# Attention query preparation: resized rings and buffers, a longer pipeline lead, and new load and swap semaphores

A Trainium2 kernel in raw Bass, reviewed for correctness before it was run.

## The reference

~~~python
import numpy as np
import jax
import jax.numpy as jnp
def _softmax(x, axis=-1):
    return jax.nn.softmax(x, axis=axis)
def _gelu(x):
    return jax.nn.gelu(x, approximate=True)
def _silu(x):
    return jax.nn.silu(x)
def _sigmoid(x):
    return jax.nn.sigmoid(x)
def _layernorm(x, axis=-1, eps=1e-05):
    m = jnp.mean(x, axis=axis, keepdims=True)
    v = jnp.var(x, axis=axis, keepdims=True)
    return (x - m) / jnp.sqrt(v + eps)
def _scatter_add(tgt, idx, src, axis=0):
    return tgt.at[idx].add(src)
def _segment_sum(src, seg, n):
    return jax.ops.segment_sum(src, seg, n)
kernel_name = 'mk_adaln_d1_jaxref_r8_e971c3'
def setup_inputs(seed: int=0):
    np.random.seed(seed)
    _w = jnp.asarray
    def _L0_attn_setup():
        import jax, jax.numpy as jnp
        import numpy as np
        B, S, HID = (1, 256, 256)
        H = 16
        Q_LORA, KV_LORA = (96, 64)
        D_NOPE, D_ROPE, D_V = (128, 64, 128)
        D_QK = D_NOPE + D_ROPE
        THETA = 10000.0
        EPS = 1e-06
        def _rms_norm(x, w, eps=EPS):
            var = jnp.mean(x * x, axis=-1, keepdims=True)
            return x * jax.lax.rsqrt(var + eps) * w
        def _rotate_half(x):
            x1 = x[..., ::2]
            x2 = x[..., 1::2]
            return jnp.stack((-x2, x1), axis=-1).reshape(x.shape)
        def _rope_cache(seq_len, dim, theta=THETA):
            inv_freq = 1.0 / theta ** (jnp.arange(0, dim, 2, dtype=jnp.float32) / dim)
            pos = jnp.arange(seq_len, dtype=jnp.float32)
            freqs = jnp.outer(pos, inv_freq)
            emb = jnp.concatenate((freqs, freqs), -1)
            return (jnp.cos(emb), jnp.sin(emb))
        def _apply_rope(x, cos, sin):
            cos = cos[None, None]
            sin = sin[None, None]
            return x * cos + _rotate_half(x) * sin
        key = jax.random.key(seed)
        ks = jax.random.split(key, 8)
        s = lambda fin: 1.0 / np.sqrt(fin)
        return {'x': jax.random.normal(ks[0], (B, S, HID), jnp.float32), 'w_qa': jax.random.normal(ks[1], (HID, Q_LORA), jnp.float32) * s(HID), 'q_a_norm_w': jnp.ones((Q_LORA,), jnp.float32), 'w_qb': jax.random.normal(ks[2], (Q_LORA, H * D_QK), jnp.float32) * s(Q_LORA), 'w_kva': jax.random.normal(ks[3], (HID, KV_LORA + D_ROPE), jnp.float32) * s(HID), 'kv_a_norm_w': jnp.ones((KV_LORA,), jnp.float32), 'w_kvb': jax.random.normal(ks[4], (KV_LORA, H * (D_NOPE + D_V)), jnp.float32) * s(KV_LORA), 'w_o': jax.random.normal(ks[5], (H * D_V, HID), jnp.float32) * s(H * D_V)}
    _L0_attn_in = _L0_attn_setup()
    def _L0_ffn_setup():
        import jax, jax.numpy as jnp
        import numpy as np
        B, S, D = (4, 256, 256)
        E, K, M = (8, 2, 128)
        key = jax.random.key(seed)
        k0, k1, k2, k3, k4 = jax.random.split(key, 5)
        d_scale = D ** (-0.5)
        m_scale = M ** (-0.5)
        return {'x': jax.random.normal(k0, (B, S, D), jnp.float32), 'w_gate': jax.random.normal(k1, (D, E), jnp.float32) * d_scale, 'wi_0': jax.random.normal(k2, (E, D, M), jnp.float32) * d_scale, 'wi_1': jax.random.normal(k3, (E, D, M), jnp.float32) * d_scale, 'wo': jax.random.normal(k4, (E, M, D), jnp.float32) * m_scale}
    _L0_ffn_in = _L0_ffn_setup()
    _L0_c = _w((lambda *s: np.random.randn(*s).astype(np.float32) * 0.05)(1, 256))
    _L0_wmod = _w((lambda *s: np.random.randn(*s).astype(np.float32) * 0.05)(256, 6 * 256) * 256 ** (-0.5))
    _d = {'L0_attn_x': _L0_attn_in['x'], 'L0_attn_w_qa': _L0_attn_in['w_qa'], 'L0_attn_q_a_norm_w': _L0_attn_in['q_a_norm_w'], 'L0_attn_w_qb': _L0_attn_in['w_qb'], 'L0_attn_w_kva': _L0_attn_in['w_kva'], 'L0_attn_kv_a_norm_w': _L0_attn_in['kv_a_norm_w'], 'L0_attn_w_kvb': _L0_attn_in['w_kvb'], 'L0_attn_w_o': _L0_attn_in['w_o'], 'L0_ffn_w_gate': _L0_ffn_in['w_gate'], 'L0_ffn_wi_0': _L0_ffn_in['wi_0'], 'L0_ffn_wi_1': _L0_ffn_in['wi_1'], 'L0_ffn_wo': _L0_ffn_in['wo'], 'L0_c': _L0_c, 'L0_wmod': _L0_wmod}
    _x0 = _d['L0_attn_x']
    _d['L0_attn_x'] = jax.random.normal(jax.random.fold_in(jax.random.key(seed), 1), (1, 2048, 256), dtype=_x0.dtype)
    del _x0
    return _d
def reference(L0_attn_x, L0_attn_w_qa, L0_attn_q_a_norm_w, L0_attn_w_qb, L0_attn_w_kva, L0_attn_kv_a_norm_w, L0_attn_w_kvb, L0_attn_w_o, L0_ffn_w_gate, L0_ffn_wi_0, L0_ffn_wi_1, L0_ffn_wo, L0_c, L0_wmod):
    def _L0_attn_ref(x, w_qa, q_a_norm_w, w_qb, w_kva, kv_a_norm_w, w_kvb, w_o):
        import jax, jax.numpy as jnp
        import numpy as np
        B, S, HID = (1, 256, 256)
        H = 16
        Q_LORA, KV_LORA = (96, 64)
        D_NOPE, D_ROPE, D_V = (128, 64, 128)
        D_QK = D_NOPE + D_ROPE
        THETA = 10000.0
        EPS = 1e-06
        def _rms_norm(x, w, eps=EPS):
            var = jnp.mean(x * x, axis=-1, keepdims=True)
            return x * jax.lax.rsqrt(var + eps) * w
        def _rotate_half(x):
            x1 = x[..., ::2]
            x2 = x[..., 1::2]
            return jnp.stack((-x2, x1), axis=-1).reshape(x.shape)
        def _rope_cache(seq_len, dim, theta=THETA):
            inv_freq = 1.0 / theta ** (jnp.arange(0, dim, 2, dtype=jnp.float32) / dim)
            pos = jnp.arange(seq_len, dtype=jnp.float32)
            freqs = jnp.outer(pos, inv_freq)
            emb = jnp.concatenate((freqs, freqs), -1)
            return (jnp.cos(emb), jnp.sin(emb))
        def _apply_rope(x, cos, sin):
            cos = cos[None, None]
            sin = sin[None, None]
            return x * cos + _rotate_half(x) * sin
        b, seq, _ = x.shape
        q = _rms_norm(x @ w_qa, q_a_norm_w) @ w_qb
        q = q.reshape(b, seq, H, D_QK).transpose(0, 2, 1, 3)
        q_nope, q_rope = (q[..., :D_NOPE], q[..., D_NOPE:])
        kv = x @ w_kva
        c_kv, k_rope = (kv[..., :KV_LORA], kv[..., KV_LORA:])
        kv_up = _rms_norm(c_kv, kv_a_norm_w) @ w_kvb
        kv_up = kv_up.reshape(b, seq, H, D_NOPE + D_V).transpose(0, 2, 1, 3)
        k_nope, v = (kv_up[..., :D_NOPE], kv_up[..., D_NOPE:])
        cos, sin = _rope_cache(seq, D_ROPE)
        q_rope = _apply_rope(q_rope, cos, sin)
        k_rope = _apply_rope(k_rope[:, None], cos, sin)
        k_rope = jnp.broadcast_to(k_rope, (b, H, seq, D_ROPE))
        q_full = jnp.concatenate((q_nope, q_rope), -1)
        k_full = jnp.concatenate((k_nope, k_rope), -1)
        scale = 1.0 / np.sqrt(D_QK)
        scores = jnp.einsum('bhsd,bhtd->bhst', q_full, k_full) * scale
        mask = jnp.tril(jnp.ones((seq, seq), bool))
        scores = jnp.where(mask[None, None], scores, jnp.finfo(scores.dtype).min)
        attn = jax.nn.softmax(scores, axis=-1)
        out = jnp.einsum('bhst,bhtd->bhsd', attn, v)
        out = out.transpose(0, 2, 1, 3).reshape(b, seq, H * D_V)
        return out @ w_o
    def _L0_ffn_ref(x, w_gate, wi_0, wi_1, wo):
        import jax, jax.numpy as jnp
        import numpy as np
        B, S, D = (4, 256, 256)
        E, K, M = (8, 2, 128)
        b, s, d = x.shape
        e = w_gate.shape[1]
        xf = x.reshape(-1, d)
        logits = jnp.dot(xf, w_gate)
        top_logits, top_idx = jax.lax.top_k(logits, K)
        weights = jax.nn.softmax(top_logits, axis=-1)
        flat_idx = top_idx.reshape(-1)
        sort_order = jnp.argsort(flat_idx)
        token_ids = sort_order // K
        sorted_x = jnp.take(xf, token_ids, axis=0)
        group_sizes = jnp.bincount(flat_idx, length=E).astype(jnp.int32)
        h0 = jax.lax.ragged_dot(sorted_x, wi_0, group_sizes)
        h1 = jax.lax.ragged_dot(sorted_x, wi_1, group_sizes)
        inter = jax.nn.silu(h0) * h1
        out_sorted = jax.lax.ragged_dot(inter, wo, group_sizes)
        unsort = jnp.argsort(sort_order)
        out = jnp.take(out_sorted, unsort, axis=0).reshape(-1, K, d)
        out = jnp.einsum('tkd,tk->td', out, weights)
        return out.reshape(b, s, d)
    x = L0_attn_x
    mod = (_silu(L0_c) @ L0_wmod).reshape(L0_c.shape[0], 6, 1, -1)
    sa, ca, ga, sb, cb, gb = (mod[:, 0], mod[:, 1], mod[:, 2], mod[:, 3], mod[:, 4], mod[:, 5])
    ga = (2 * (ga >= 0) - 1) * jnp.maximum(jnp.abs(ga), 0.25)
    gb = (2 * (gb >= 0) - 1) * jnp.maximum(jnp.abs(gb), 0.25)
    h = _layernorm(x, axis=-1) * (1 + ca) + sa
    x = x + ga * _L0_attn_ref(h, L0_attn_w_qa, L0_attn_q_a_norm_w, L0_attn_w_qb, L0_attn_w_kva, L0_attn_kv_a_norm_w, L0_attn_w_kvb, L0_attn_w_o)
    h = _layernorm(x, axis=-1) * (1 + cb) + sb
    x = x + gb * _L0_ffn_ref(h, L0_ffn_w_gate, L0_ffn_wi_0, L0_ffn_wi_1, L0_ffn_wo)
    return x
_drawn_inputs = setup_inputs
def setup_inputs(seed=0):
    import zlib
    import numpy as np
    out = dict(_drawn_inputs(seed))
    spreads = {'L0_attn_q_a_norm_w': (1.0, 0.6), 'L0_attn_kv_a_norm_w': (1.0, 0.6)}
    factors = {}
    for name, (base, spread) in spreads.items():
        noise = np.random.default_rng([zlib.crc32(name.encode()), seed]).standard_normal(out[name].shape)
        drawn = base * np.exp(spread * noise) if base else spread * noise
        out[name] = jnp.asarray(drawn.astype(out[name].dtype))
    for name, factor in factors.items():
        out[name] = (out[name] * factor).astype(out[name].dtype)
    return out
~~~

## The kernel before

This version passed the check below.

Parts that the change does not touch are left out, as marked.

~~~python
import itertools
import math
from contextlib import ExitStack
import numpy as np
import concourse.bass as bass
import concourse.mybir as mybir
F32 = mybir.dt.float32
F32R = mybir.dt.float32r
BF16 = mybir.dt.bfloat16
F16 = mybir.dt.float16
U32 = mybir.dt.uint32
ACT = mybir.ActivationFunctionType
ALU = mybir.AluOpType
AXX = mybir.AxisListType.X
P = 128
S, D = 2048, 256
H, QL, KVL = 16, 96, 64
DN, DR, DV = 128, 64, 128
E, M = 8, 128
NT = S // P
NP = H // 2
KD = D // P
BT = 4
NB = NT // BT
BW = BT * P
MASK_AT = BW - P
SCALE = 1.0 / math.sqrt(DN + DR)
LN_EPS, RMS_EPS = 1e-5, 1e-6
MASKED = -1.0e30
LOWEST = -3.0e38
P_SCALE = 1024.0
NG = NT // BT
PAIRS = [(hp, g) for hp in range(NP) for g in ((3, 1, 2, 0) if hp else (0, 1, 2, 3))]
ITEMS = [(hp, g, h) for hp, g in PAIRS for h in range(2)]
NI = len(ITEMS)
UNITS = []
FIRST_UNIT = []
for _k, (_, _g, _) in enumerate(ITEMS):
    FIRST_UNIT.append(len(UNITS))
    UNITS += [(_k, 2 * _n, None) for _n in range(2 * _g)] + [(_k, BT * _g, 0), (_k, BT * _g + 2, 2)]
NU = len(UNITS)
FIRST_UNIT.append(NU)
CHUNKS = [(_k, _t, _c, BT if _c < _g else _t + 1) for _k, (_, _g, _) in enumerate(ITEMS) for _t in range(BT) for _c in range(_g + 1)]
NC = len(CHUNKS)
FIRST_CHUNK = [2 * u for u in FIRST_UNIT]
PT_RING, SHIFTS, Q_SLOTS, MAXIMA = 4, 4, 3, 4
AHEAD, PREP_AHEAD = 5, 6
CHUNK_ROUND = [0] * NC
for _c in reversed(range(NC)):
    _due = FIRST_UNIT[CHUNKS[_c][0]] - AHEAD
    _most = 3 if _c < FIRST_CHUNK[6] else 2
    CHUNK_ROUND[_c] = _due if _c + _most >= NC else min(_due, CHUNK_ROUND[_c + 1], CHUNK_ROUND[_c + _most] - 1)
SHIFT_ROUND = [FIRST_UNIT[i] - 3 for i in range(NI)]
PREP_ROUND = [0] * len(PAIRS)
for _p in reversed(range(len(PAIRS))):
    PREP_ROUND[_p] = min([CHUNK_ROUND[FIRST_CHUNK[2 * _p]] - PREP_AHEAD] + [r - 4 for r in PREP_ROUND[_p + 1:_p + 2]])
ROUNDS = range(PREP_ROUND[0], NU + 2)
CHUNKS_AT = {r: [] for r in ROUNDS}
for _c, _r in enumerate(CHUNK_ROUND):
    CHUNKS_AT[_r].append(_c)
def chunks_at(r, half):
    n = (len(CHUNKS_AT[r]) + 1) // 2
    return CHUNKS_AT[r][n:] if half else CHUNKS_AT[r][:n]
SHIFT_AT = {r: i for i, r in enumerate(SHIFT_ROUND)}
PREP_AT = {r + n: (p, n) for p, r in enumerate(PREP_ROUND) for n in range(4)}
ITEM_MAX_AT = {FIRST_UNIT[i] - AHEAD: i for i in range(NI)}
assert len(SHIFT_AT) == len(ITEM_MAX_AT) == NI and len(PREP_AT) == 4 * len(PAIRS)
WORK_ORDER = []
for _r in ROUNDS:
    WORK_ORDER += [("max", c) for c in CHUNKS_AT[_r]]
    WORK_ORDER += [("shift", SHIFT_AT[_r])] if _r in SHIFT_AT else []
    WORK_ORDER += [("q", *PREP_AT[_r])] if _r in PREP_AT and PREP_AT[_r][1] < 2 else []
WORK = {w: n for n, w in enumerate(WORK_ORDER)}
def seen_by(n):
    use = WORK_ORDER[n]
    return {"max": {"v": 1}, "shift": {"a": 1}, "q": {"v": 3} if use[-1] == 0 else {"a": 2}}[use[0]]
SEEN = {e: [0, *itertools.accumulate(seen_by(n).get(e, 0) for n in range(len(WORK_ORDER)))] for e in "av"}
def live(u, half):
    d = UNITS[u][2]
    return 0 if d is None else (d + half) * P
def seed_on_vector(u):
    return UNITS[u][2] == 2
OPS = [0, *itertools.accumulate(1 if d is None else 2 for _, _, d in UNITS)]
SEEDS = {e: [0, *itertools.accumulate(seed_on_vector(u) == (e == "v") for u in range(NU))] for e in "av"}
def adaln_block_kernel(nc, x, w_qa, q_norm, w_qb, w_kva, kv_norm, w_kvb, w_o, w_gate, wi_0, wi_1, wo, c, wmod,
                       cos_t, sin_t, cos_k, sin_k, out):
    stack = ExitStack()
    def sb(scope, name, shape, dt=F32):
        return scope.enter_context(nc.sbuf_tensor(name, shape, dt))
    def sem(name):
        return stack.enter_context(nc.semaphore(name))
    with stack:
        pair0, pair1 = (stack.enter_context(nc.psum_tensor(f"pair{n}", [P, 2, BW], F32)) for n in range(2))
        bank = [pair[:, half, :] for pair in (pair0, pair1) for half in range(2)]
        bank += [stack.enter_context(nc.psum_tensor(f"bank{n}", [P, BW], F32)) for n in range(4, 8)]
# ... lines 96 to 112 left out
        wq_dram = nc.dram_tensor("wq_parts", (2, NP, QL, 2 * P), F32, kind="Internal").ap()
# ... lines 114 to 117 left out
def prepare(nc, sb, sem, k):
# ... lines 119 to 122 left out
    with ExitStack() as own:
# ... lines 124 to 180 left out
        def product_of(n):
            return bank[6][0:QL, :] if n == 2 else bank[6 + n][:, :]
        def abs_view(w, g, hd):
            at = P + hd * KVL
            return w[:, 4 * g:4 * g + 4, at:at + KVL], bank[g][0:QL, :].rearrange(
                "p (j two n) -> p j two n", two=2, n=KVL)[:, :, hd, :]
        with nc.Block() as block:
            @block.sync
            def _(sp):
# ... lines 190 to 196 left out
                sp.dma_start(wov, k["w_o"].rearrange("(h p) n -> p h n", p=P)).then_inc(ld_o, 16)
                sp.wait_ge(wqh_ok, 4 + len(moves))
                sp.wait_ge(wql_ok, 4 + len(moves))
                for part, w in enumerate((wq_hi, wq_lo)):
                    raw = w[:, :, :].bitcast(F32)
                    sp.dma_start(wq_dram[part, 0:NP].rearrange("g p n -> p g n"), raw).then_inc(wq_out, 16)
                sp.wait_ge(wq_out, 32)
            @block.gpsimd
            def _(pool):
# ... lines 206 to 218 left out
                for b in range(NB):
# ... lines 220 to 224 left out
                    pool.tensor_tensor(out=kk[:, :, KVL:KVL + DR], in0=kk[:, :, KVL:KVL + DR], in1=krot[:, :, :],
                                       op=ALU.add).then_inc(kk_ok, 1)
                    pool.wait_ge(kk_a, b * (3 * BT) + 3 * BT)
                    vb = values[:, bass.ds(b * BT, BT), :]
# ... lines 229 to 233 left out
            def _(act):
# ... lines 235 to 241 left out
                for n, (kind, g) in enumerate(groups):
                    if n % 2 == 0:
                        act.wait_ge(wt_mm, n + 1)
                        to, of = group_out(kind, g)
                        act.activation(to, of, ACT.Copy).then_inc(wt_a, 1)
                act.wait_ge(wscaled, 2)
                for at, of in moves:
                    act.activation(half_cols(wq_hi, at), of, ACT.Copy).then_inc(wqh_ok, 1)
                for g in range(2):
                    act.wait_ge(abs_mm, g + 1)
                    for hd in range(2):
                        to, of = abs_view(wq_hi, g, hd)
                        act.activation(to, of, ACT.Copy).then_inc(wqh_ok, 1)
                act.wait_ge(mod_ok, 2)
                def normed(b):
# ... lines 257 to 260 left out
                def turn(b, last):
# ... lines 262 to 268 left out
                    for t in range(BT):
                        of = bank[2 + t][:, :]
                        act.wait_ge(kk_v, b * (3 * BT) + 3 * t + 3)
                        act.activation(qn[:, t, :], of[:, 0:QL], ACT.Copy, scale=rms[:, t, 0:1]).then_inc(kk_a, 1)
                        for at in (0, KVL + DR):
                            act.activation(kk[:, t, at:at + KVL], of[:, QL:QL + KVL], ACT.Copy,
# ... lines 275 to 277 left out
                    for n, (hi, _) in enumerate(kt):
                        act.wait_ge(kk_mm, b * 3 + n + 1)
                        act.activation(block_of(hi, n, b), product_of(n), ACT.Copy).then_inc(hi_ok, 1)
                normed(0)
                for b in range(NB - 1):
# ... lines 283 to 285 left out
            def _(dve):
# ... lines 287 to 294 left out
                for n, (kind, g) in enumerate(groups):
                    if n % 2 == 1:
                        dve.wait_ge(wt_mm, n + 1)
                        to, of = group_out(kind, g)
                        dve.tensor_copy(to, of).then_inc(wt_v, 1)
                dve.wait_ge(ld_x, 16)
                for t in range(NT):
# ... lines 302 to 305 left out
                dve.wait_ge(mv_ok, NT)
                dve.tensor_scalar(rstd[:, :], mv[:, :, 1], LN_EPS, None, ALU.add).then_inc(var_ok, 1)
                for n, (at, of) in enumerate(moves):
                    dve.wait_ge(wqh_ok, n + 1)
                    dve.tensor_tensor(out=half_cols(wq_lo, at), in0=of, in1=half_cols(wq_hi, at).bitcast(F32),
                                      op=ALU.subtract).then_inc(wql_ok, 1)
                for g in range(2):
                    for hd in range(2):
                        dve.wait_ge(wqh_ok, len(moves) + 2 * g + 2)
                        to, of = abs_view(wq_lo, g, hd)
                        hi, _ = abs_view(wq_hi, g, hd)
                        dve.tensor_tensor(out=to, in0=of, in1=hi.bitcast(F32), op=ALU.subtract).then_inc(wql_ok, 1)
                dve.wait_ge(mod_mm, 1)
                dve.tensor_copy(modc[:, :, :], bank[6][:, 0:4 * KD].rearrange("p (j k) -> p j k", k=KD)).then_inc(mod_ok, 1)
                dve.wait_ge(mod_ok, 1)
                odd_rows = modc[:, :, :].rearrange("p (a two) k -> p a two k", two=2)[:, :, 1, :]
                dve.tensor_scalar(odd_rows, odd_rows, 1.0, None, ALU.add).then_inc(mod_ok, 1)
                dve.wait_ge(mod_mm, 2)
                raw = bank[7][:, :]
# ... lines 325 to 332 left out
                dve.wait_ge(gate_parts, 4)
                dve.scalar_tensor_tensor(out=both, in0=both, scalar=-1.0, in1=size[:, :], op0=ALU.add, op1=ALU.mult).then_inc(gate_ok, 1)
                dve.wait_ge(gate_ok, 1)
                for n in range(NP // 2):
# ... lines 337 to 345 left out
                def turn(b, last):
# ... lines 347 to 350 left out
                    dve.wait_ge(ms_ok, b * 2 * BT + 2 * BT)
                    dve.tensor_scalar(rms[:, :, :], ms[:, :, :], RMS_EPS, None, ALU.add).then_inc(mse_ok, 1)
                    for t in range(BT):
                        rope = bank[2 + t][:, QL + KVL:QL + KVL + DR]
# ... lines 355 to 357 left out
                        to = kk[:, t, KVL:KVL + DR].rearrange("p (e i) -> p i e", e=2)
                        dve.tensor_tensor(out=to, in0=swapped, in1=by_cos, op=ALU.mult).then_inc(kk_v, 1)
                        to = krot[:, t, :].rearrange("p (e i) -> p i e", e=2)
                        for e in range(2):
# ... lines 362 to 373 left out
            def _(pe):
# ... lines 375 to 408 left out
                for n in range(NP // 2):
# ... lines 410 to 413 left out
                    last.then_inc(vo_mm, 1)
                pe.wait_ge(wql_ok, 4 + len(moves))
                pe.wait_ge(vo_ok, NP // 2)
                pe.wait_ge(ld_a, 32)
# ... lines 418 to 423 left out
                def turn(b, last_turn):
# ... lines 425 to 433 left out
                    pe.wait_ge(kk_a, b * (3 * BT) + 3 * BT)
                    for n, at in enumerate((0, KVL)):
                        pe.wait_ge(lo_ok, b * 3 + 3)
                        for t in range(BT):
                            last = pe.transpose(bank[6 + n][:, t * P:t * P + P], kk[:, t, at:at + P], ident[:, :])
                        last.then_inc(kk_mm, 1)
                    pe.wait_ge(lo_ok, b * 3 + (3 + 1))
                    for t in range(BT):
                        last = pe.transpose(bank[6][0:QL, t * P:t * P + P], qn[:, t, :], ident[:, :])
                    last.then_inc(kk_mm, 1)
                flip(0)
                for b in range(NB - 1):
                    turn(b, False)
                turn(NB - 1, True)
def attend(nc, sb, sem, k):
    bank, lat, ident, wq_dram, values = k["bank"], k["lat"], k["ident"], k["wq_dram"], k["values"]
    ident16, mask16 = k["ident16"], k["mask16"]
    kt_hi, kt_lo = (k["kt_a_hi"], k["kt_b_hi"]), (k["kt_a_lo"], k["kt_b_lo"])
    ql = (k["ql_hi"], k["ql_lo"])
    s_pair = [k["pair0"], k["pair1"]]
    o_bank, work_bank = bank[4], bank[5:8]
    with ExitStack() as own:
        wq = [sb(own, f"wq_pair_{p}", [QL, 2 * P], F32R) for p in ("hi", "lo")]
        turn_by = sb(own, "turn_by", [P, 2, 2, BW])
        q_hi = sb(own, "q_hi", [P, Q_SLOTS, 2, BW], F32R)
        q_lo = sb(own, "q_lo", [P, Q_SLOTS, 2, BW], F32R)
        qf = sb(own, "qf", [P, 2, BW])
        by_sin = sb(own, "by_sin", [P, BW])
        swapped = sb(own, "swapped", [P, BW])
        sign = sb(own, "sign", [P, 1])
        pt = sb(own, "pt", [P, PT_RING, 2, BW])
        pt_lo = sb(own, "pt_lo", [P, PT_RING, 2, BW], F16)
        shift = sb(own, "shift", [P, SHIFTS, BW])
        mx = k["gates"][:, 0, 0:MAXIMA * BT * NG].rearrange("p (m t g) -> p m t g", t=BT, g=NG)
        nmx = sb(own, "nmx", [P, 2, BT])
        spread = sb(own, "spread", [P, 2, BT, P], F32R)
        ones_r = sb(own, "ones_r", [P, P], F32R)
        wq_in = sem("wq_in")
        turn_in = [sem(f"turn_in_{n}") for n in range(2)]
        q_sum = sem("q_sum")
        q_swapped = sem("q_swapped")
        sign_ok = sem("sign_ok")
        q_hi_ok = sem("q_hi_ok")
        q_lo_ok = sem("q_lo_ok")
        opened = sem("opened")
        consts_ok = sem("consts_ok")
        work_done = sem("work_done")
        work_seen = {e: sem(f"work_seen_{e}") for e in "av"}
        item_max = sem("item_max")
        spread_ok = sem("spread_ok")
        seeded = {e: sem(f"seeded_{e}") for e in "av"}
        s_done = sem("s_done")
        exp_done = sem("exp_done")
        low_ok = sem("low_ok")
        pv_done = sem("pv_done")
        o_seen = sem("o_seen")
        def wait_seen(eng, n):
            for e in seen_by(n):
                eng.wait_ge(work_seen[e], SEEN[e][n + 1])
        def work_of(n):
            return work_bank[n % 3]
        ROT, PLAIN = (slice(DR, P), slice(0, DR)), (slice(0, DR), slice(DR, P))
        with nc.Block() as block:
            @block.sync
            def _(sp):
                def loads(p):
                    hp, g = PAIRS[p]
                    if p == 0 or hp != PAIRS[p - 1][0]:
                        if p > 0:
                            sp.wait_ge(work_done, WORK[("q", p - 1, 1)] + 1)
                        for part in range(2):
                            sp.dma_start(wq[part][:, :].bitcast(F32), wq_dram[part, hp]).then_inc(wq_in, 16)
                    if p > 1:
                        wait_seen(sp, WORK[("q", p - 2, 0)])
                    for n, name in enumerate(("cos_t", "sin_t")):
                        of = k[name].rearrange("(i e) (j g p) -> e i j g p", e=2, j=BT, g=NG)[:, :, :, g, :]
                        for half in range(2):
                            for e in range(2):
                                at = half * DR + e * (DR // 2)
                                sp.dma_start(turn_by[at:at + DR // 2, p % 2, n, :].rearrange("d (j p) -> d j p", j=BT),
                                             of[(e + n) % 2]).then_inc(turn_in[p % 2], 16)
                def swap(p):
                    wait_seen(sp, WORK[("q", p, 0)])
                    if p > 0:
                        sp.wait_ge(q_sum, 2 * p)
                    for at in range(0, P, DR // 2):
                        sp.dma_start(swapped[at:at + DR // 2, :], by_sin[at ^ (DR // 2):(at ^ (DR // 2)) + DR // 2, :]).then_inc(q_swapped, 16)
                loads(0)
                for p in range(len(PAIRS)):
                    if p + 1 < len(PAIRS):
                        loads(p + 1)
                    swap(p)
                sp.wait_ge(q_swapped, 64 * len(PAIRS))
                sp.wait_ge(wq_in, 32 * NP)
                for n in range(2):
                    sp.wait_ge(turn_in[n], 128 * (len(PAIRS) // 2))
            @block.gpsimd
            def _(pool):
                pool.memset(ones_r[:, :].bitcast(F32), 1.0).then_inc(consts_ok, 1)
                def query_sum(p, r):
                    if r >= 0:
                        pool.wait_ge(low_ok, OPS[r + 1])
                    pool.wait_ge(q_swapped, 64 * p + 64)
                    for hd in range(2):
                        pool.tensor_tensor(out=qf[ROT[hd], hd, :], in0=swapped[ROT[hd], :], in1=qf[ROT[hd], hd, :],
                                           op=ALU.add).then_inc(q_sum, 1)
                        pool.wait_ge(q_sum, 2 * p + hd + 1)
                def query_low(p):
                    for hd in range(2):
                        pool.wait_ge(q_hi_ok, 2 * p + hd + 1)
                        pool.tensor_tensor(out=q_lo[:, p % Q_SLOTS, hd, :], in0=qf[:, hd, :],
                                           in1=q_hi[:, p % Q_SLOTS, hd, :].bitcast(F32), op=ALU.subtract).then_inc(q_lo_ok, 1)
                def low_parts(u):
                    at = u % PT_RING
                    if UNITS[u][2] is None:
                        pool.wait_ge(exp_done, OPS[u + 1])
                        full = pt[:, at].rearrange("p a n -> p (a n)")
                        pool.tensor_tensor(out=pt_lo[:, at].rearrange("p a n -> p (a n)"), in0=full, in1=cut(full),
                                           op=ALU.subtract).then_inc(low_ok, 1)
                    else:
                        for half in range(2):
                            pool.wait_ge(exp_done, OPS[u] + 1 + half)
                            full = pt[:, at, half, live(u, half):]
                            pool.tensor_tensor(out=pt_lo[:, at, half, live(u, half):], in0=full, in1=cut(full),
                                               op=ALU.subtract).then_inc(low_ok, 1)
                for r in ROUNDS:
                    if 0 <= r < NU:
                        low_parts(r)
                    p, part = PREP_AT.get(r, (0, 4))
                    if part == 2:
                        query_sum(p, r)
                    if part == 3:
                        query_low(p)
            @block.scalar
            def _(act):
                def query_plain(p):
                    n = WORK[("q", p, 1)]
                    if p > 0:
                        act.wait_ge(q_lo_ok, 2 * p)
                    act.wait_ge(work_done, n + 1)
                    for hd in range(2):
                        act.activation(qf[PLAIN[hd], hd, :], work_of(n)[PLAIN[hd], :], ACT.Copy).then_inc(work_seen["a"], 1)
                def query_high(p):
                    if p >= Q_SLOTS:
                        act.wait_ge(s_done, 2 * FIRST_UNIT[2 * (p - Q_SLOTS) + 2])
                    wait_seen(act, WORK[("q", p, 1)])
                    act.wait_ge(q_sum, 2 * p + 2)
                    for hd in range(2):
                        act.activation(q_hi[:, p % Q_SLOTS, hd, :], qf[:, hd, :], ACT.Copy).then_inc(q_hi_ok, 1)
                def shift_rows(item):
                    n = WORK[("shift", item)]
                    act.wait_ge(work_done, n + 1)
                    if item >= SHIFTS:
                        act.wait_ge(seeded["v"], item - SHIFTS + 1)
                    act.activation(shift[:, item % SHIFTS, :], work_of(n)[:, :], ACT.Copy,
                                   bias=math.log(P_SCALE)).then_inc(work_seen["a"], 1)
                def seed(u):
                    item = UNITS[u][0]
                    if u == FIRST_UNIT[item]:
                        wait_seen(act, WORK[("shift", item)])
                    if u >= 2:
                        act.wait_ge(exp_done, OPS[u - 1])
                    else:
                        act.wait_ge(opened, 1)
                    act.activation(s_pair[u % 2][:, :, :], shift[:, item % SHIFTS:item % SHIFTS + 1, :].to_broadcast([P, 2, BW]),
                                   ACT.Copy).then_inc(seeded["a"], 1)
                def exponentials(u):
                    at = u % PT_RING
                    if u >= PT_RING:
                        act.wait_ge(pv_done, u - PT_RING + 1)
                    if UNITS[u][2] is None:
                        act.wait_ge(s_done, 2 * u + 2)
                        act.activation(pt[:, at], s_pair[u % 2][:, :, :], ACT.Exp).then_inc(exp_done, 1)
                    else:
                        for half in range(2):
                            act.wait_ge(s_done, 2 * u + 1 + half)
                            act.activation(pt[:, at, half, live(u, half):], s_pair[u % 2][:, half, live(u, half):],
                                           ACT.Exp).then_inc(exp_done, 1)
                for r in ROUNDS:
                    if 0 <= r < NU:
                        exponentials(r)
                    if r in SHIFT_AT:
                        shift_rows(SHIFT_AT[r])
                    if 0 <= r + 2 < NU and not seed_on_vector(r + 2):
                        seed(r + 2)
                    p, part = PREP_AT.get(r, (0, 4))
                    if part == 1:
                        query_plain(p)
                    if part == 3:
                        query_high(p)
            @block.vector
            def _(dve):
                def query_turn(p):
                    n = WORK[("q", p, 0)]
                    if p > 0:
                        dve.wait_ge(q_lo_ok, 2 * p)
                        dve.wait_ge(q_swapped, 64 * p)
                    else:
                        dve.wait_ge(sign_ok, 3)
                    dve.wait_ge(turn_in[p % 2], 128 * (p // 2 + 1))
                    dve.wait_ge(work_done, n + 1)
                    dve.scalar_tensor_tensor(out=by_sin[:, :], in0=work_of(n)[:, :], scalar=sign[:, :], in1=turn_by[:, p % 2, 1, :],
                                             op0=ALU.mult, op1=ALU.mult).then_inc(work_seen["v"], 1)
                    for hd in range(2):
                        dve.tensor_tensor(out=qf[ROT[hd], hd, :], in0=work_of(n)[ROT[hd], :], in1=turn_by[ROT[hd], p % 2, 0, :],
                                          op=ALU.mult).then_inc(work_seen["v"], 1)
                def maximum(c):
                    item, t, part, n = CHUNKS[c]
                    w = WORK[("max", c)]
                    dve.wait_ge(work_done, w + 1)
                    of, to = work_of(w)[:, 0:n * P], mx[:, item % MAXIMA, t, part:part + 1]
                    if part == ITEMS[item][1]:
                        dve.tensor_tensor_reduce(out=of, in0=of, in1=mask16[:, BW - n * P:], scale=1.0, scalar=LOWEST, op0=ALU.add,
                                                 op1=ALU.max, accum_out=to).then_inc(work_seen["v"], 1)
                    else:
                        dve.tensor_reduce(out=to, in_=of, axis=AXX, op=ALU.max).then_inc(work_seen["v"], 1)
                def item_shift(item):
                    g = ITEMS[item][1]
                    wait_seen(dve, WORK[("max", FIRST_CHUNK[item + 1] - 1)])
                    dve.tensor_reduce(out=nmx[:, item % 2, :], in_=mx[:, item % MAXIMA, :, 0:g + 1], axis=AXX, op=ALU.max,
                                      negate=True).then_inc(item_max, 1)
                    dve.wait_ge(item_max, item + 1)
                    if item > 1:
                        dve.wait_ge(work_done, WORK[("shift", item - 2)] + 1)
                    dve.tensor_tensor(out=spread[:, item % 2], in0=ident[:, :].unsqueeze(1).to_broadcast([P, BT, P]),
                                      in1=nmx[:, item % 2, :].unsqueeze(2).to_broadcast([P, BT, P]),
                                      op=ALU.mult).then_inc(spread_ok, 1)
                def seed(u):
                    item = UNITS[u][0]
                    dve.wait_ge(exp_done, OPS[u - 1])
                    wait_seen(dve, WORK[("shift", item)])
                    dve.tensor_copy(s_pair[u % 2][:, :, 2 * P:],
                                    shift[:, item % SHIFTS:item % SHIFTS + 1, 2 * P:].to_broadcast([P, 2, 2 * P])).then_inc(seeded["v"], 1)
                def evacuate(u):
                    item, _, d = UNITS[u]
# ... lines 669 to 671 left out
                    dve.tensor_copy(lat[:, BT * g:BT * g + BT, head * (KVL + 1):head * (KVL + 1) + KVL + 1],
                                    o_bank[:, 0:BT * (KVL + 1)].rearrange("p (t n) -> p t n", t=BT)).then_inc(o_seen, 1)
                dve.memset(sign[:, :], 1.0).then_inc(sign_ok, 1)
                dve.wait_ge(sign_ok, 1)
                for at in (DR // 2, DR + DR // 2):
                    dve.memset(sign[at:at + DR // 2, :], -1.0).then_inc(sign_ok, 1)
                for r in ROUNDS:
                    for c in CHUNKS_AT[r]:
# ... lines 680 to 690 left out
            def _(pe):
                def query_products(p, part):
                    hp, g = PAIRS[p]
                    n = WORK[("q", p, part)]
                    if part == 0:
                        loads = 1 + sum(a[0] != b[0] for a, b in zip(PAIRS[:p], PAIRS[1:p + 1]))
                        pe.wait_ge(wq_in, 32 * loads)
                    if n >= 3:
                        wait_seen(pe, n - 3)
                    w = [wq[a][:, part * P:part * P + P] for a in range(2)]
                    x = [ql[a][:, g * BW:g * BW + BW] for a in range(2)]
                    for m, (a, b) in enumerate(((0, 0), (0, 1), (1, 0))):
                        last = pe.matmul(work_of(n)[:, :], w[a], x[b], start=(m == 0), stop=(m == 2))
                    last.then_inc(work_done, 1)
                def maximum(c):
                    item, t, part, n = CHUNKS[c]
# ... lines 707 to 709 left out
                    if c == FIRST_CHUNK[item]:
                        pe.wait_ge(q_hi_ok, item + 1)
                    cols = max(n * P, 2 * P)
                    q = q_hi[:, item // 2 % Q_SLOTS, h, t * P:t * P + P]
                    pe.matmul(work_of(w)[:, 0:cols], q, kt_hi[h][:, part * BW:part * BW + cols], start=True,
                              stop=True).then_inc(work_done, 1)
                def shift_rows(item):
                    n = WORK[("shift", item)]
                    wait_seen(pe, n - 3)
                    pe.wait_ge(spread_ok, item + 1)
                    pe.matmul(work_of(n)[:, :], ones_r[:, :], spread[:, item % 2].rearrange("p t n -> p (t n)"), start=True,
                              stop=True).then_inc(work_done, 1)
                def scores(u, half):
                    item, j, d = UNITS[u]
                    h = ITEMS[item][2]
                    if half == 0:
# ... lines 726 to 731 left out
                        if u == FIRST_UNIT[item]:
                            pe.wait_ge(q_lo_ok, item + 1)
                    at = min(live(u, half), 2 * P)
                    to = s_pair[u % 2][:, half, at:]
# ... lines 736 to 740 left out
                def weigh(u):
# ... lines 742 to 745 left out
                    for half in range(2):
                        pe.wait_ge(low_ok, OPS[u + 1] - (0 if d is None or half else 1))
                        for t in range(0 if d is None else d + half, BT):
                            to = o_bank[:, t * (KVL + 1):t * (KVL + 1) + KVL + 1]
# ... lines 750 to 778 left out
def experts(nc, sb, sem, k):
# ... lines 780 to 783 left out
    with ExitStack() as own:
# ... lines 785 to 851 left out
        PASSES = ((0, 0), (0, 1), (1, 0))
        front_tile = {e: e for e in range(BT)}
        NORM_AT = BT
        with nc.Block() as block:
            @block.sync
            def _(sp):
                sp.dma_start(xs[:, :, :], k["x"].rearrange("a (t p) d -> p (a t) d", p=P)).then_inc(dma["x2_in"], 16)
                for i, (n, kd) in enumerate(pieces):
# ... lines 860 to 862 left out
                    if i >= len(stage):
                        sp.wait_ge(w_lo, 2 + i - len(stage))
                    sp.dma_start(stage[i % len(stage)], k[f"wi_{n}"].rearrange("e (k p) m -> k p e m", p=P)[kd]).then_inc(wi_in[i], 16)
                sp.dma_start(wg[:, :, :], k["w_gate"].rearrange("(k p) e -> p k e", p=P)).then_inc(dma["wg_in"], 16)
                rows = k["out"].rearrange("a (t p) d -> p (a t) d", p=P)
# ... lines 868 to 902 left out
            def _(act):
                def flip_high(f, t, first=False):
# ... lines 905 to 908 left out
                    for half in range(2):
                        act.wait_ge(flipped, f * (2 * BT) + (4 + 2 * t + half + 1))
                        act.activation(lat_slot(t, first)[0][:, 4 * half:4 * half + 4, :].rearrange("p j n -> p (j n)"),
                                       front_bank[half][:, :], ACT.Copy).then_inc(lath_ok, 1)
                def normed(f):
                    for kd in range(KD):
# ... lines 915 to 917 left out
                def normed_high(f):
                    act.wait_ge(ht2_ok, f * KD + KD)
                    for kd in range(KD):
                        act.activation(ht_hi[:, kd, :], ht[:, kd, :], ACT.Copy).then_inc(hth_ok, 1)
                def expert_silu(b, e):
                    act.wait_ge(up_mm, b * E + (e + 1))
                    act.wait_ge(inl_ok, b * E + (e + 1))
                    act.activation(silu[:, e % 2, :], up_bank[e % 2][0][:, :], ACT.Silu).then_inc(silu_ok, 1)
                def expert_high(b, e):
                    act.wait_ge(inner_ok, b * E + (2 + e + 1))
                    act.wait_ge(down_mm, b * (BT * E) + BT * (e + 1))
                    act.activation(inner_hi[:, e % 2, :], inner[:, e % 2, :], ACT.Copy).then_inc(inh_ok, 1)
                def turn(b, last):
                    f = b + 1
                    for e in range(E):
# ... lines 933 to 943 left out
                        if e == NORM_AT and not last:
                            normed(f)
                act.activation(wvo_hi[:, :, :], w_vo[:, :, :], ACT.Copy).then_inc(w_hi, 1)
                flip_high(0, 0, True)
                for i, (n, kd) in enumerate(pieces):
                    if i + 1 < BT:
                        flip_high(0, i + 1, True)
                    act.wait_ge(wi_in[i], 16)
                    act.activation(wi_hi[n][:, kd], stage[i % len(stage)], ACT.Copy).then_inc(w_hi, 1)
                normed(0)
                normed_high(0)
                act.wait_ge(whole_ok, 1)
                act.activation(wo_hi[:, :, :], wo[:, :, :], ACT.Copy).then_inc(w_hi, 1)
                expert_silu(0, 0)
                expert_high(0, 0)
# ... lines 959 to 962 left out
            def _(dve):
# ... lines 964 to 970 left out
                def add_attention(f, t, first=False):
                    tile = xs[:, bass.ds(f * BT + t, 1), :].rearrange("p a d -> p (a d)")
                    dve.wait_ge(att_mm, f * BT + (t + 1))
                    dve.tensor_tensor(out=tile, in0=att_bank(t, first)[:, 0:D], in1=tile, op=ALU.add).then_inc(y_ok, 1)
                    dve.wait_ge(y_ok, f * BT + (t + 1))
                    dve.memset(turnstile[:, :], 0.0)
                    dve.bn_stats(stats[:, t, :], tile).then_inc(st2_ok, 1)
                def normalise(f):
# ... lines 979 to 982 left out
                    dve.wait_ge(mv2_ok, f * BT + BT)
                    dve.tensor_scalar(rstd[:, :], mv[:, :, 1], LN_EPS, None, ALU.add).then_inc(var2_ok, 1)
                    dve.wait_ge(rstd2_ok, f + 1)
                    for t in range(BT):
# ... lines 987 to 1007 left out
                def weigh(f):
                    dve.wait_ge(ratio_ok, f + 1)
                    dve.tensor_scalar(total[:, :], ratio[:, :], 1.0, None, ALU.add).then_inc(tot_ok, 1)
                    dve.wait_ge(tot_ok, f + 1)
                    dve.reciprocal(first_w[:, :], total[:, :]).then_inc(w1_ok, 1)
# ... lines 1013 to 1020 left out
                    dve.wait_ge(routes, f * (2 * BT) + 2 * BT)
                    dve.tensor_tensor(out=route[:, :, :], in0=route1[:, :, :], in1=route2[:, :, :], op=ALU.add).then_inc(route_ok, 1)
                    dve.wait_ge(route_ok, f + 1)
                def expert_inner(b, e):
# ... lines 1025 to 1031 left out
                def expert_add(b, e):
                    for t in range(BT):
                        tile = xs[:, bass.ds(b * BT + t, 1), :].rearrange("p a d -> p (a d)")
                        dve.wait_ge(down_mm, b * (BT * E) + (2 * BT + BT * e + t // 2 * 2 + 2))
                        dve.scalar_tensor_tensor(out=tile, in0=down_bank[t // 2][:, (t % 2) * D:(t % 2) * D + D],
                                                 scalar=route[:, t, e:e + 1], in1=tile, op0=ALU.mult,
                                                 op1=ALU.add).then_inc(down_read, 1)
                def turn(b, last):
                    f = b + 1
# ... lines 1041 to 1086 left out
                normed_low(0)
                dve.wait_ge(w_hi, 2 + len(pieces))
                dve.tensor_tensor(out=wo_lo[:, :, :], in0=wo[:, :, :], in1=wo_hi[:, :, :].bitcast(F32),
                                  op=ALU.subtract).then_inc(w_lo, 1)
# ... lines 1091 to 1098 left out
            def _(pe):
# ... lines 1100 to 1187 left out
                gate(0)
                pe.wait_ge(w_lo, 1 + len(pieces))
                up(0, 0)
                pe.wait_ge(w_lo, 2 + len(pieces))
                for b in range(NB - 1):
                    turn(b, False)
                turn(NB - 1, True)
NAMES = ["L0_attn_x", "L0_attn_w_qa", "L0_attn_q_a_norm_w", "L0_attn_w_qb", "L0_attn_w_kva", "L0_attn_kv_a_norm_w",
# ... lines 1196 to 1201 left out
def kernel(**inputs):
# ... lines 1203 to 1211 left out
    args = [nc.dram_tensor(n, a.shape, mybir.dt.from_np(a.dtype), kind="ExternalInput").ap() for n, a in arrays.items()]
    out = nc.dram_tensor("out_0", (1, S, D), F32, kind="ExternalOutput").ap()
# ... lines 1214 to 1217 left out
~~~

## The change

The change gives the rotary query preparation more slack, so that no engine stalls on the swap DMAs or on the previous pair's split. Products start two rounds earlier, the sum runs three rounds after them and the high/low split five. `qf` and `swapped` become double buffers indexed by pair parity. The space comes from a single-buffered `turn_by`, reloaded once its reader is done, and from a three-slot `shift` ring.

~~~diff
--- before.py
+++ after.py
@@ -42,10 +42,10 @@
 FIRST_UNIT.append(NU)
 CHUNKS = [(_k, _t, _c, BT if _c < _g else _t + 1) for _k, (_, _g, _) in enumerate(ITEMS) for _t in range(BT) for _c in range(_g + 1)]
 NC = len(CHUNKS)
 FIRST_CHUNK = [2 * u for u in FIRST_UNIT]
-PT_RING, SHIFTS, Q_SLOTS, MAXIMA = 4, 4, 3, 4
-AHEAD, PREP_AHEAD = 5, 6
+PT_RING, SHIFTS, Q_SLOTS, MAXIMA = 4, 3, 3, 4
+AHEAD, PREP_AHEAD = 5, 8
 CHUNK_ROUND = [0] * NC
 for _c in reversed(range(NC)):
     _due = FIRST_UNIT[CHUNKS[_c][0]] - AHEAD
     _most = 3 if _c < FIRST_CHUNK[6] else 2
@@ -61,11 +61,13 @@
 def chunks_at(r, half):
     n = (len(CHUNKS_AT[r]) + 1) // 2
     return CHUNKS_AT[r][n:] if half else CHUNKS_AT[r][:n]
 SHIFT_AT = {r: i for i, r in enumerate(SHIFT_ROUND)}
-PREP_AT = {r + n: (p, n) for p, r in enumerate(PREP_ROUND) for n in range(4)}
+PREP_AT = {r + n: (p, n) for p, r in enumerate(PREP_ROUND) for n in range(2)}
+SUM_AT = {r + 3: p for p, r in enumerate(PREP_ROUND)}
+SPLIT_AT = {r + 5: p for p, r in enumerate(PREP_ROUND)}
 ITEM_MAX_AT = {FIRST_UNIT[i] - AHEAD: i for i in range(NI)}
-assert len(SHIFT_AT) == len(ITEM_MAX_AT) == NI and len(PREP_AT) == 4 * len(PAIRS)
+assert len(SHIFT_AT) == len(ITEM_MAX_AT) == NI and len(PREP_AT) == 2 * len(PAIRS)
 WORK_ORDER = []
 for _r in ROUNDS:
     WORK_ORDER += [("max", c) for c in CHUNKS_AT[_r]]
     WORK_ORDER += [("shift", SHIFT_AT[_r])] if _r in SHIFT_AT else []
@@ -453,14 +455,14 @@
     s_pair = [k["pair0"], k["pair1"]]
     o_bank, work_bank = bank[4], bank[5:8]
     with ExitStack() as own:
         wq = [sb(own, f"wq_pair_{p}", [QL, 2 * P], F32R) for p in ("hi", "lo")]
-        turn_by = sb(own, "turn_by", [P, 2, 2, BW])
+        turn_by = sb(own, "turn_by", [P, 2, BW])
         q_hi = sb(own, "q_hi", [P, Q_SLOTS, 2, BW], F32R)
         q_lo = sb(own, "q_lo", [P, Q_SLOTS, 2, BW], F32R)
-        qf = sb(own, "qf", [P, 2, BW])
+        qf = sb(own, "qf", [P, 2, 2, BW])
         by_sin = sb(own, "by_sin", [P, BW])
-        swapped = sb(own, "swapped", [P, BW])
+        swapped = sb(own, "swapped", [P, 2, BW])
         sign = sb(own, "sign", [P, 1])
         pt = sb(own, "pt", [P, PT_RING, 2, BW])
         pt_lo = sb(own, "pt_lo", [P, PT_RING, 2, BW], F16)
         shift = sb(own, "shift", [P, SHIFTS, BW])
@@ -468,11 +470,11 @@
         nmx = sb(own, "nmx", [P, 2, BT])
         spread = sb(own, "spread", [P, 2, BT, P], F32R)
         ones_r = sb(own, "ones_r", [P, P], F32R)
         wq_in = sem("wq_in")
-        turn_in = [sem(f"turn_in_{n}") for n in range(2)]
+        turn_in = sem("turn_in")
         q_sum = sem("q_sum")
-        q_swapped = sem("q_swapped")
+        q_swapped = [sem(f"q_swapped_{n}") for n in range(2)]
         sign_ok = sem("sign_ok")
         q_hi_ok = sem("q_hi_ok")
         q_lo_ok = sem("q_lo_ok")
         opened = sem("opened")
@@ -495,54 +497,54 @@
         ROT, PLAIN = (slice(DR, P), slice(0, DR)), (slice(0, DR), slice(DR, P))
         with nc.Block() as block:
             @block.sync
             def _(sp):
-                def loads(p):
-                    hp, g = PAIRS[p]
-                    if p == 0 or hp != PAIRS[p - 1][0]:
-                        if p > 0:
-                            sp.wait_ge(work_done, WORK[("q", p - 1, 1)] + 1)
-                        for part in range(2):
-                            sp.dma_start(wq[part][:, :].bitcast(F32), wq_dram[part, hp]).then_inc(wq_in, 16)
-                    if p > 1:
-                        wait_seen(sp, WORK[("q", p - 2, 0)])
+                def weights(hp):
+                    for part in range(2):
+                        sp.dma_start(wq[part][:, :].bitcast(F32), wq_dram[part, hp]).then_inc(wq_in, 16)
+                def tables(p):
                     for n, name in enumerate(("cos_t", "sin_t")):
-                        of = k[name].rearrange("(i e) (j g p) -> e i j g p", e=2, j=BT, g=NG)[:, :, :, g, :]
+                        of = k[name].rearrange("(i e) (j g p) -> e i j g p", e=2, j=BT, g=NG)[:, :, :, PAIRS[p][1], :]
                         for half in range(2):
                             for e in range(2):
                                 at = half * DR + e * (DR // 2)
-                                sp.dma_start(turn_by[at:at + DR // 2, p % 2, n, :].rearrange("d (j p) -> d j p", j=BT),
-                                             of[(e + n) % 2]).then_inc(turn_in[p % 2], 16)
+                                sp.dma_start(turn_by[at:at + DR // 2, n, :].rearrange("d (j p) -> d j p", j=BT),
+                                             of[(e + n) % 2]).then_inc(turn_in, 16)
                 def swap(p):
                     wait_seen(sp, WORK[("q", p, 0)])
-                    if p > 0:
-                        sp.wait_ge(q_sum, 2 * p)
+                    if p > 1:
+                        sp.wait_ge(q_sum, 2 * p - 2)
                     for at in range(0, P, DR // 2):
-                        sp.dma_start(swapped[at:at + DR // 2, :], by_sin[at ^ (DR // 2):(at ^ (DR // 2)) + DR // 2, :]).then_inc(q_swapped, 16)
-                loads(0)
+                        of = at ^ (DR // 2)
+                        sp.dma_start(swapped[at:at + DR // 2, p % 2, :], by_sin[of:of + DR // 2, :]).then_inc(q_swapped[p % 2], 16)
+                weights(PAIRS[0][0])
+                tables(0)
                 for p in range(len(PAIRS)):
+                    swap(p)
                     if p + 1 < len(PAIRS):
-                        loads(p + 1)
-                    swap(p)
-                sp.wait_ge(q_swapped, 64 * len(PAIRS))
+                        tables(p + 1)
+                    if p + 1 < len(PAIRS) and PAIRS[p + 1][0] != PAIRS[p][0]:
+                        sp.wait_ge(work_done, WORK[("q", p, 1)] + 1)
+                        weights(PAIRS[p + 1][0])
+                for n in range(2):
+                    sp.wait_ge(q_swapped[n], 64 * (len(PAIRS) // 2))
                 sp.wait_ge(wq_in, 32 * NP)
-                for n in range(2):
-                    sp.wait_ge(turn_in[n], 128 * (len(PAIRS) // 2))
+                sp.wait_ge(turn_in, 128 * len(PAIRS))
             @block.gpsimd
             def _(pool):
                 pool.memset(ones_r[:, :].bitcast(F32), 1.0).then_inc(consts_ok, 1)
                 def query_sum(p, r):
                     if r >= 0:
                         pool.wait_ge(low_ok, OPS[r + 1])
-                    pool.wait_ge(q_swapped, 64 * p + 64)
+                    pool.wait_ge(q_swapped[p % 2], 64 * (p // 2) + 64)
                     for hd in range(2):
-                        pool.tensor_tensor(out=qf[ROT[hd], hd, :], in0=swapped[ROT[hd], :], in1=qf[ROT[hd], hd, :],
-                                           op=ALU.add).then_inc(q_sum, 1)
+                        pool.tensor_tensor(out=qf[ROT[hd], p % 2, hd, :], in0=swapped[ROT[hd], p % 2, :],
+                                           in1=qf[ROT[hd], p % 2, hd, :], op=ALU.add).then_inc(q_sum, 1)
                         pool.wait_ge(q_sum, 2 * p + hd + 1)
                 def query_low(p):
                     for hd in range(2):
                         pool.wait_ge(q_hi_ok, 2 * p + hd + 1)
-                        pool.tensor_tensor(out=q_lo[:, p % Q_SLOTS, hd, :], in0=qf[:, hd, :],
+                        pool.tensor_tensor(out=q_lo[:, p % Q_SLOTS, hd, :], in0=qf[:, p % 2, hd, :],
                                            in1=q_hi[:, p % Q_SLOTS, hd, :].bitcast(F32), op=ALU.subtract).then_inc(q_lo_ok, 1)
                 def low_parts(u):
                     at = u % PT_RING
                     if UNITS[u][2] is None:
@@ -558,29 +560,28 @@
                                                op=ALU.subtract).then_inc(low_ok, 1)
                 for r in ROUNDS:
                     if 0 <= r < NU:
                         low_parts(r)
-                    p, part = PREP_AT.get(r, (0, 4))
-                    if part == 2:
-                        query_sum(p, r)
-                    if part == 3:
-                        query_low(p)
+                    if r in SUM_AT:
+                        query_sum(SUM_AT[r], r)
+                    if r in SPLIT_AT:
+                        query_low(SPLIT_AT[r])
             @block.scalar
             def _(act):
                 def query_plain(p):
                     n = WORK[("q", p, 1)]
-                    if p > 0:
-                        act.wait_ge(q_lo_ok, 2 * p)
+                    if p > 1:
+                        act.wait_ge(q_lo_ok, 2 * p - 2)
                     act.wait_ge(work_done, n + 1)
                     for hd in range(2):
-                        act.activation(qf[PLAIN[hd], hd, :], work_of(n)[PLAIN[hd], :], ACT.Copy).then_inc(work_seen["a"], 1)
+                        act.activation(qf[PLAIN[hd], p % 2, hd, :], work_of(n)[PLAIN[hd], :], ACT.Copy).then_inc(work_seen["a"], 1)
                 def query_high(p):
                     if p >= Q_SLOTS:
                         act.wait_ge(s_done, 2 * FIRST_UNIT[2 * (p - Q_SLOTS) + 2])
                     wait_seen(act, WORK[("q", p, 1)])
                     act.wait_ge(q_sum, 2 * p + 2)
                     for hd in range(2):
-                        act.activation(q_hi[:, p % Q_SLOTS, hd, :], qf[:, hd, :], ACT.Copy).then_inc(q_hi_ok, 1)
+                        act.activation(q_hi[:, p % Q_SLOTS, hd, :], qf[:, p % 2, hd, :], ACT.Copy).then_inc(q_hi_ok, 1)
                 def shift_rows(item):
                     n = WORK[("shift", item)]
                     act.wait_ge(work_done, n + 1)
                     if item >= SHIFTS:
@@ -618,25 +619,26 @@
                         seed(r + 2)
                     p, part = PREP_AT.get(r, (0, 4))
                     if part == 1:
                         query_plain(p)
-                    if part == 3:
-                        query_high(p)
+                    if r in SPLIT_AT:
+                        query_high(SPLIT_AT[r])
             @block.vector
             def _(dve):
                 def query_turn(p):
                     n = WORK[("q", p, 0)]
+                    if p > 1:
+                        dve.wait_ge(q_lo_ok, 2 * p - 2)
                     if p > 0:
-                        dve.wait_ge(q_lo_ok, 2 * p)
-                        dve.wait_ge(q_swapped, 64 * p)
+                        dve.wait_ge(q_swapped[(p - 1) % 2], 64 * ((p - 1) // 2) + 64)
                     else:
                         dve.wait_ge(sign_ok, 3)
-                    dve.wait_ge(turn_in[p % 2], 128 * (p // 2 + 1))
+                    dve.wait_ge(turn_in, 128 * (p + 1))
                     dve.wait_ge(work_done, n + 1)
-                    dve.scalar_tensor_tensor(out=by_sin[:, :], in0=work_of(n)[:, :], scalar=sign[:, :], in1=turn_by[:, p % 2, 1, :],
+                    dve.scalar_tensor_tensor(out=by_sin[:, :], in0=work_of(n)[:, :], scalar=sign[:, :], in1=turn_by[:, 1, :],
                                              op0=ALU.mult, op1=ALU.mult).then_inc(work_seen["v"], 1)
                     for hd in range(2):
-                        dve.tensor_tensor(out=qf[ROT[hd], hd, :], in0=work_of(n)[ROT[hd], :], in1=turn_by[ROT[hd], p % 2, 0, :],
+                        dve.tensor_tensor(out=qf[ROT[hd], p % 2, hd, :], in0=work_of(n)[ROT[hd], :], in1=turn_by[ROT[hd], 0, :],
                                           op=ALU.mult).then_inc(work_seen["v"], 1)
                 def maximum(c):
                     item, t, part, n = CHUNKS[c]
                     w = WORK[("max", c)]
~~~

## The check

The check is the build for the chip, then a run in the instruction-level simulator with its race detector on. The run must end, and the outputs must be finite and agree with the reference within bounds. The ways it can end:

A. it passes
B. a data race: two accesses to the same memory (SBUF, PSUM or DRAM) that nothing orders, a PSUM bank conflict among them
C. a semaphore race: a wait that different increments can meet, or an increment or clear that is not ordered with a wait and can change what the wait sees
D. deadlock or hang: instructions wait on each other for ever, whether the build finds the cycle, the simulator stops, or the run times out
E. NaN or inf turns up in an output or on the way
F. wrong values: finite, but they differ from the reference by more than the check allows
G. a read of memory that was never written or still holds another tile's data, or an access out of bounds
H. the build refuses the kernel: no space, an operand or instruction that the hardware rules do not allow, or a check of the builder such as low-precision accumulation
I. the chip stops the program with an error

## The review, before the run

**Schedule.** `PREP_AHEAD` grows by 2 and the chain term stays at −4, so every `PREP_ROUND` moves exactly two rounds earlier. The pairs start at −15, −11, −4, 4, 20, 36, 44, 56, 60 and so on. The smallest gap is 4. The split at +5 therefore falls in its old round, at least three rounds before the pair's first chunk. Keys of `SUM_AT` and `SPLIT_AT` are distinct. sum(p+1) comes at least two rounds after split(p), so `q_sum` and `q_lo_ok` advance pair by pair.

**`qf[p % 2]`.** DVE and ACT write it, Pool adds in place, and ACT and Pool read it. Both writers wait `q_lo_ok >= 2 * p - 2`, which means pairs 0..p−2 are split. Each `query_low` follows its `q_hi_ok`, so the ACT read is covered too. Pairs 0 and 1 use fresh slots.

**`swapped[p % 2]`.** The DMA waits `q_sum >= 2 * p - 2`, so both adds of pair p−2 are done. Pool waits `64 * (p // 2) + 64` on the same parity, and four DMAs of 16 give 64 per use.

**`by_sin` (single).** `query_turn(p)` waits `q_swapped[(p - 1) % 2]` at `64 * ((p - 1) // 2) + 64`, so the previous swap has finished reading.

**`turn_by` (now single).** `tables(p + 1)` follows `swap(p)` in the sync queue. `swap(p)` opens with `wait_seen(sp, WORK[("q", p, 0)])`, which counts all three DVE reads. No reload overtakes a reader.

**Semaphore mixing.** The Trainium skill's DMA page warns that two DMAs in flight on one semaphore can satisfy an early wait.
- `turn_in` gets 8 × 16 = 128 per pair. The next group is issued only after DVE has passed the previous wait.
- `q_swapped[p % 2]` is next incremented by swap(p+2). That swap follows Pool's sum(p) through `q_sum >= 2p + 2`, and DVE's turn(p+1).
- Final totals agree: 1024 for each `q_swapped`, 4096 for `turn_in`, 256 for `wq_in`. The 4096 is twice the old maximum; nothing shown sets a limit near it.

**`wq`.** It is reloaded only after `work_done` passes `WORK[("q", p, 1)] + 1`. The sequence of loads matches PE's `32 * loads`.

**`shift`, three slots.** `shift_rows(item)` waits `seeded["v"] >= item - 2`. Each item has one vector seed, its last unit, so this covers item−3. That seed sits at round `FIRST_UNIT[item-2] - 3` and the overwrite at `FIRST_UNIT[item] - 3`, at least four rounds later. ACT's own seeds of the old item are covered by its waits on `s_done` ahead of the exponentials of those units, since PE waits for each seed before it adds the scores.

**Deadlock, the least trusted place.** The second query product now often shares a round with a shift, for example 5, 21 and 37. In rounds 21 and 37 the jobs are then max, max, shift, q1.
- There the shift waits for job n−3, the previous round's q0 turn on DVE, and q1 waits for this round's first maximum.
- ACT runs `shift_rows`, then any seed, then `query_plain`, in the same order as `WORK_ORDER`.
- At gap 4, `query_plain(p+1)` precedes `query_high(p)` in one round. It needs only q1 of p+1 and the split of p−1, neither of which depends on `query_high(p)`.
- Sync stops for q(p,1) only after issuing swap(p) and tables(p+1), so it blocks nothing that product needs.
- `query_high` keeps its old round against `s_done`; for pair 3 of head pairs 1 to 6 it is B+21 against units up to B+16.

No cycle found. The omitted PE and DVE loop bodies are unchanged and should need only parts 0 and 1.

**Space and shapes.** Per partition, `turn_by` −4 KiB, `qf` +4, `swapped` +2, `shift` −2: net zero. The semaphore count is unchanged. Slices keep their partition starts and become [128, 512], [64, 512] or [32, 512] as before.

**Numerics and initialisation.** The arithmetic is identical. All four 32-row blocks of `swapped` and all of `qf` are written before being read.

Chances: A 0.89, B 0.03, C 0.02, D 0.03, E 0.00, F 0.01, G 0.01, H 0.01, I 0.00.
Forecast: A.

## The result

The version failed with a data race.

~~~text
RaceCondition: Serialization hazard (Pool instruction with Q7 core 4 reading SBUF partitions 64-79 then Pool instruction with Q7 core 0 reading SBUF partitions 64-79): the earlier instruction is Pool instruction #35 and engine Pool is only synchronized with Pool instructions through #33 when the current instruction issues; two Q7 cores both reading, or both writing, the same 16 SBUF partitions at the same time can corrupt data and hang the Pool engine (seen on trn2 hardware). Make the Pool engine wait for the earlier instruction's completion before it issues the current one.
Earlier instruction:
I-1258 :  PL TensorTensor wait:S[q_hi_ok]>=2 out=[dt.float32r@q_lo_set+512:[[3072, 128], [1, 512]]] in=[dt.float32@qf_set+512:[[2048, 128], [1, 512]], dt.float32@q_hi_set+512:[[3072, 128], [1, 512]]] op=AluOpType.subtract  update:S[q_lo_ok]++1
Current instruction:
I-1260 :  PL TensorTensor wait:S[q_swapped_1]>=64 out=[dt.float32@qf_set+132096:[[2048, 64], [1, 512]]] in=[dt.float32@swapped_set+66048:[[1024, 64], [1, 512]], dt.float32@qf_set+132096:[[2048, 64], [1, 512]]] op=AluOpType.add  update:S[q_sum]++1
~~~

## The repair

A later version passed the same check. Against the failing version:

~~~diff
--- before.py
+++ after.py
@@ -529,18 +529,20 @@
                     sp.wait_ge(q_swapped[n], 64 * (len(PAIRS) // 2))
                 sp.wait_ge(wq_in, 32 * NP)
                 sp.wait_ge(turn_in, 128 * len(PAIRS))
             @block.gpsimd
             def _(pool):
                 pool.memset(ones_r[:, :].bitcast(F32), 1.0).then_inc(consts_ok, 1)
                 def query_sum(p, r):
                     if r >= 0:
                         pool.wait_ge(low_ok, OPS[r + 1])
+                    if min(SPLIT_AT) < r:
+                        pool.wait_ge(q_lo_ok, 2 * sum(n < r for n in SPLIT_AT))
                     pool.wait_ge(q_swapped[p % 2], 64 * (p // 2) + 64)
                     for hd in range(2):
                         pool.tensor_tensor(out=qf[ROT[hd], p % 2, hd, :], in0=swapped[ROT[hd], p % 2, :],
                                            in1=qf[ROT[hd], p % 2, hd, :], op=ALU.add).then_inc(q_sum, 1)
                         pool.wait_ge(q_sum, 2 * p + hd + 1)
                 def query_low(p):
                     for hd in range(2):
                         pool.wait_ge(q_hi_ok, 2 * p + hd + 1)
                         pool.tensor_tensor(out=q_lo[:, p % Q_SLOTS, hd, :], in0=qf[:, p % 2, hd, :],
~~~

## Why

The fault lies on the Pool engine, between two of its own instructions. Their addresses identify them.

- **Earlier instruction.** It waits `q_hi_ok>=2` and reads `qf_set+512`, which is slot 0, `hd` 1. That is the second half of `query_low(0)`. It covers 128 partitions, and by the message its Q7 core 4 reads partitions 64-79.
- **Current instruction.** A `qf` row now holds 2048 elements, so `qf_set+132096` is 64 × 2048 + 1024: partition 64, slot 1, `hd` 0. With `q_swapped_1>=64` this is the first add of `query_sum(1)`, on `ROT[0]`. It covers 64 partitions from 64, and by the message core 0 serves partitions 64-79.

The two touch different slots of `qf`, so no bytes conflict. What conflicts is that two cores read the same 16 partitions and nothing makes Pool wait for the first.

The old version had an ordering here, through other engines. `query_turn(p)` waited `dve.wait_ge(q_lo_ok, 2 * p)`, so the turn of pair 1 followed both subtractions of pair 0. `swap(1)` followed that turn through `wait_seen`, and Pool's sum followed the swap through `q_swapped`.

The change relaxed the wait to `if p > 1: dve.wait_ge(q_lo_ok, 2 * p - 2)`. That is right for the two slots of `qf`, but for pair 1 it is no wait at all. The chain from `query_low(0)` to `query_sum(1)` is cut.

Pool's own guard does not help there: `if r >= 0: pool.wait_ge(low_ok, OPS[r + 1])`. Counting out `PREP_ROUND` gives −15, −11, −4, 4 for the first pairs. Pool's order is then sum(0) at −12, low(0) at −10, sum(1) at −8, low(1) at −6, sum(2) at −1. At −8 the guard is skipped, and only `q_swapped[1]` is waited for. The wait on `q_sum` behind sum(0) was issued before low(0), so it cannot cover it.

By the same count sum(2) against low(1) has the same hole. Its turn waits only for `q_lo_ok` 2, and −1 is still below 0. In the old schedule that sum stood at round 0, where the guard applies. This second place was not run; the checker stopped at the first. From round 0 on, `low_parts(r)` stands behind the earlier splits in Pool's queue, and the `low_ok` wait should cover them if Pool instructions complete in order.

The repair is the pair of lines `if min(SPLIT_AT) < r:` and `pool.wait_ge(q_lo_ok, 2 * sum(n < r for n in SPLIT_AT))`. In `query_sum(1)` the value is 2, in `query_sum(2)` it is 4. A sum precedes a split of its own round in the loop, so `n < r` counts just the splits already issued. The increment sits on the subtraction itself, so Pool waits for its completion before the add issues. That cures the overlap and does not merely quiet the checker. It adds no cycle, since Pool waits only for work ahead of it in its own queue. The diff holds nothing else.

The evidence does not settle how the tool numbers Pool instructions (#33, #35), nor whether the two would really have overlapped in time.

## On a chip

The tool's message says this overlap can corrupt data and hang the Pool engine and was seen on trn2 hardware, so harm on a chip is possible. The Trainium skill's GPSIMD Engine Reference supports the lack of order: consecutive Pool instructions are no barrier between the Q7 cores. The harm it names is a stale read, and its map puts core k on partitions 16k to 16k+15; that core 0 serves partitions 64-79 here, and that two reads can do harm, rests on the tool's message. Whether low(0) would still be running when the swap DMAs of pair 1 land is not shown.

## The review in hindsight

The review worked out the very wait that opened the hole: "Both writers wait `q_lo_ok >= 2 * p - 2`, which means pairs 0..p−2 are split." It checked this for the bytes of `qf` and stopped. It did not ask what else the old `2 * p` had been ordering.

The schedule paragraph says "sum(p+1) comes at least two rounds after split(p), so `q_sum` and `q_lo_ok` advance pair by pair." The counts do advance so, but that is order in Pool's queue; the review did not ask whether split(p) has completed when sum(p+1) issues.

Two printed lines suggest that Pool has to be held against itself: `pool.wait_ge(q_sum, 2 * p + hd + 1)` right after Pool's own add, and the `low_ok` wait in `query_sum`. Asking why they exist, and putting in the review's own −11 for pair 1, gives a sum at −8, where `if r >= 0` drops the guard. The step from 128 rows in `query_low` to `ROT[hd]` in `query_sum` was also in view, and was checked only for start partition and shape.

## What to carry to other kernels

When a wait is relaxed because a buffer got a second slot, list everything the old wait ordered through other engines, not only the bytes of that buffer. On Pool, check each instruction against the earlier Pool instructions not yet waited for whose partition ranges differ: without a wait for completion, by the tool's message, two Q7 cores can be on the same 16 partitions even when the bytes are disjoint. When a schedule moves earlier, recheck guards such as `if r >= 0`, since work may slide into the rounds they skip.
